# A change to a kernel

A Trainium2 kernel in raw Bass. Each change is traced through the code before it is run; then its result is given, and at the end why.

## The inputs

From the reference program:

~~~python
kernel_name = 'mk_adaln_ffn_d4_seqx_r4_0440f0'
~~~

The reference program's inputs, by name, type and shape:

~~~text
x: float32 [64, 64, 256]
itok_B_0_7: int32 [64]
condB_zX: float32 [64]
condB_zY: float32 [64]
condB_zR: float32 [64]
itok_B_0_30: int32 [64]
L0_cond_weight: float32 [8, 256, 256]
L0_cond_bias: float32 [8, 256]
L0_ffn_cn_w1: float32 [256, 256]
L0_ffn_cn_b1: float32 [256]
L0_ffn_cn_w2: float32 [256, 128]
L0_ffn_cn_b2: float32 [128]
L0_ffn_cn_w3: float32 [128, 64]
L0_ffn_cn_b3: float32 [64]
L0_ffn_cn_w4: float32 [64, 1]
L0_ffn_cn_b4: float32 [1]
L0_ffn_gc_w1: float32 [256, 128]
L0_ffn_gc_b1: float32 [128]
L0_ffn_gc_w2: float32 [128, 64]
L0_ffn_gc_b2: float32 [64]
L0_ffn_gc_w3: float32 [64, 1]
L0_ffn_gc_b3: float32 [1]
L0_ffn_adaptive_range: float32 [1]
L1_ffn_W_in: float32 [256, 1024]
L1_ffn_b_in: float32 [1024]
L1_ffn_W_out: float32 [1024, 256]
L1_ffn_b_out: float32 [256]
L2_cond_W: float32 [32, 256, 256]
L2_cond_b: float32 [32, 256]
L2_ffn_w1: float32 [256, 1024]
L2_ffn_b1: float32 [1024]
L2_ffn_w2: float32 [1024, 256]
L2_ffn_b2: float32 [256]
L3_cond_W1: float32 [256, 1024]
L3_cond_b1: float32 [1024]
L3_cond_W2: float32 [1024, 192]
L3_cond_b2: float32 [192]
L3_cond_We: float32 [8, 1024, 64]
L3_cond_be: float32 [8, 64]
L3_ffn_router_w: float32 [256, 8]
L3_ffn_router_b: float32 [8]
L3_ffn_sw1: float32 [256, 512]
L3_ffn_sb1: float32 [512]
L3_ffn_sw2: float32 [512, 256]
L3_ffn_sb2: float32 [256]
L3_ffn_rw1: float32 [8, 256, 512]
L3_ffn_rb1: float32 [8, 512]
L3_ffn_rw2: float32 [8, 512, 256]
L3_ffn_rb2: float32 [8, 256]
~~~

## The kernel

This version passes the check below. Parts that the changes do not touch are left out, as marked.

~~~python
import concourse.bass as bass
from concourse import mybir
ALU = mybir.AluOpType
ACT = mybir.ActivationFunctionType
F32 = mybir.dt.float32
F32R = mybir.dt.float32r
BF16 = mybir.dt.bfloat16
I32 = mybir.dt.int32
U32 = mybir.dt.uint32
AX = mybir.AxisListType
ds, ts = bass.ds, bass.ts
class Names(dict):
# ... lines 13 to 15 left out
BATCH, SEQ, D = 64, 64, 256
# ... lines 17 to 19 left out
NC = T // CH
BPC = CH // SEQ
# ... lines 22 to 28 left out
def segments(eng, cuts, body):
    for lo, hi in zip(cuts, cuts[1:]):
        if hi - lo == 1:
            body(lo, lo)
        else:
            with eng.Fori(lo, hi) as step:
                body(step, lo)
# ... lines 36 to 39 left out
def per_batch(ap, n=BPC):
# ... lines 41 to 68 left out
    m.base = (nc.sbuf_base + 31) // 32 * 32
# ... lines 70 to 94 left out
def prepare(nc, m, d, sem):
# ... lines 96 to 119 left out
    with nc.psum_tensor("prep_psum", [P, 5, 512], F32) as ps:
# ... lines 121 to 167 left out
        with nc.Block() as block:
# ... lines 169 to 179 left out
            def _(dve):
# ... lines 181 to 208 left out
                for name in ("cnw1", "cnw2", "cnw3", "cnw4"):
                    nc.vector.tensor_tensor(m[name + "L"][:], stage[name][:],
                                            m[name + "H"][:].bitcast(F32), ALU.subtract)
# ... lines 212 to 226 left out
def layer0(nc, m, d, sem):
# ... lines 228 to 253 left out
    with nc.psum_tensor("l0_tok", [P, CH], F32) as ps_tok, nc.psum_tensor("l0_turn", [P, CH], F32) as ps_turn, \
# ... lines 255 to 267 left out
        def _(pe):
            def pair(c, rep, q):
# ... lines 270 to 273 left out
                for b in (c * BPC + 2 * q, c * BPC + 2 * q + 1):
# ... lines 275 to 286 left out
            def body(j, rep):
# ... lines 288 to 307 left out
                if rep < NC + 2:
                    if rep >= 1:
                        pe.wait_ge(sem.g_act, j)
                    if rep < NC:
                        pe.wait_ge(sem.sums, j + 1)
                        for k in range(KD):
                            last = nc.tensor.matmul(ps_g[:, 0:BPC], gcw1[:, k], gsum[:, j % 2, ts(k, BPC)], start=k == 0, stop=k == KD - 1)
# ... lines 315 to 358 left out
            segments(pe, CUTS, body)
        @block.scalar
        def _(act):
# ... lines 362 to 366 left out
            def body(j, rep):
# ... lines 368 to 382 left out
                if rep < NC + 2:
# ... lines 384 to 390 left out
                    if rep < NC:
                        last = nc.scalar.activation(g1, ps_g[:, 0:BPC], ACT.Gelu, bias=bias(m, "gc_b1"), scale=1.0 / SEQ)
# ... lines 393 to 426 left out
            segments(act, CUTS, body)
        @block.vector
        def _(dve):
            def cond(c, rep):
                if rep >= 2:
                    dve.wait_ge(sem.g_mm, c - 1)
                for h in range(KD):
                    dve.wait_ge(sem.turn_mm, KD * c + h + 1)
                    nc.vector.tensor_tensor(by_batch(m.Y[:, h, ds(c * CH, CH)]), by_batch(ps_turn[:]),
                                            per_batch(m.cond0[:, ds(h * BATCH + c * BPC, BPC)]), ALU.add)\
# ... lines 437 to 440 left out
                for h in range(KD):
                    last = nc.vector.tensor_reduce(gsum[:, c % 2, ts(h, BPC)], by_batch(m.Y[:, h, ds(c * CH, CH)]), AX.X, ALU.add)
                last.then_inc(sem.sums, 1)
            def body(j, rep):
                upd = within(rep - 4, 0, NITEM)
                u = j - 4
                if rep < NITEM:
                    for h in range(KD):
# ... lines 449 to 451 left out
                        nc.vector.tensor_tensor(m.h1L[:, j % 2, h], m.h1F[:, h], m.h1H[:, j % 2, h].bitcast(F32),
                                                ALU.subtract).then_inc(sem.h1_low, 1)
                if upd:
# ... lines 455 to 460 left out
                    nc.vector.scalar_tensor_tensor(by_batch(m.cs[:]), by_batch(m.th[:]), sc(m, m.AMUL),
                                                   per_batch(m.coupl_b[:, ds(uc * BPC, BPC)]), ALU.mult, ALU.add)\
# ... lines 463 to 465 left out
                if within(rep - 1, 0, NITEM):
# ... lines 467 to 470 left out
                    nc.vector.tensor_tensor(m.h2L[:, i % 2], m.h2F[:], m.h2H[:, i % 2].bitcast(F32), ALU.subtract)\
                      .then_inc(sem.h2_low, 1)
                if within(rep - 2, 0, NITEM):
# ... lines 474 to 477 left out
                    nc.vector.tensor_tensor(m.h3L[:, i % 2], m.h3F[:], m.h3H[:, i % 2].bitcast(F32), ALU.subtract)\
                      .then_inc(sem.h3_low, 1)
                if within(rep - 2, 0, NC):
                    i = j - 2
                    dve.wait_ge(sem.g_act, j + 1)
                    nc.vector.tensor_scalar(m.coupl_b[:, ds(i * BPC, BPC)], tg, sc(m, m.GMUL), sc(m, m.TENTH),
# ... lines 484 to 486 left out
                if upd:
# ... lines 488 to 491 left out
                    nc.vector.tensor_tensor(m.Y[:, 1, ds(uc * CH, CH)], m.Y[:, 1, ds(uc * CH, CH)], m.t1[:], ALU.subtract)\
# ... lines 493 to 500 left out
            segments(dve, CUTS, body)
        @block.gpsimd
        def _(pool):
            def low(c, done, made, at):
                for h in range(KD):
                    pool.wait_ge(made, 2 * at + h + 1)
                    pool.tensor_tensor(m.YL[:, h, ds(c * CH, CH)], m.Y[:, h, ds(c * CH, CH)],
                                       m.YH[:, h, ds(c * CH, CH)].bitcast(F32), ALU.subtract).then_inc(done, 1)
            def body(j, rep):
                upd = within(rep - 4, 0, NITEM)
                u = j - 4
                if upd:
                    uc = u % NC
                    pool.wait_ge(sem.cs_done, u + 1)
                    if rep - 4 >= 1:
                        pool.wait_ge(sem.y_upd, 2 * u)
                    pool.tensor_tensor(m.t1[:], m.cs[:], m.Y[:, 0, ds(uc * CH, CH)], ALU.mult).then_inc(sem.t1_done, 1)
                if rep + 2 < NC:
                    low(j + 2, sem.yl_cond, sem.yh_cond, j + 2)
                if upd and rep - 4 < LAST_SPLIT:
                    low(uc, sem.yl_upd, sem.yh_upd, u)
            low(0, sem.yl_cond, sem.yh_cond, 0)
            low(1, sem.yl_cond, sem.yh_cond, 1)
            segments(pool, CUTS, body)
FF1 = 1024
KF1 = FF1 // P
def layer1(nc, m, d, sem):
# ... lines 528 to 609 left out
    with nc.psum_tensor("l1_lap", [P, 2, CH], F32) as ps_lap, nc.psum_tensor("l1_u", [P, 2, CH], F32) as ps_u, \
            nc.psum_tensor("l1_wt", [P, 2, 1024], BF16) as ps_w, nc.Block() as block:
        @block.tensor
        def _(pe):
            def body(c, rep):
                pe.wait_ge(sem.x1_sum, 2 * c + 2)
                for h in range(KD):
                    if rep >= 1:
                        pe.wait_ge(sem.du_a, 2 * c - 1 + h)
                    for k in range(KD):
                        nc.tensor.matmul(ps_lap[:, h], m.lap[:, k, ts(h, P)], m.X[:, k, ds(c * CH, CH)],
                                         start=k == 0, stop=k == KD - 1)
                    x = by_batch(m.X[:, h, ds(c * CH, CH)])
                    u = by_batch(ps_u[:, h])
                    nc.tensor.matmul(u[:, :, 1:64], m.ident[:], x[:, :, 0:63], start=True, stop=False)
                    nc.tensor.matmul(u[:, :, 1:63], m.ident[:], x[:, :, 2:64], start=False, stop=False)
                    nc.tensor.matmul(u[:, :, 0:1], m.ident[:], x[:, :, 1:2], start=False, stop=False)
                    nc.tensor.matmul(u[:, :, 0:64:63], m.ident[:], x[:, :, 1:63:61], start=False, stop=True)\
                      .then_inc(sem.lap_mm, 1)
# ... lines 629 to 637 left out
            segments(pe, [1, NC], body)
# ... lines 639 to 657 left out
        def _(dve):
# ... lines 659 to 676 left out
            def body(c, rep):
                if rep + 1 < NC:
                    add(c + 1, rep + 1)
                for h in range(KD):
                    i = 2 * c + h
                    dve.wait_ge(sem.lap_mm, i + 1)
                    nc.vector.tensor_tensor(by_batch(m.ub[:, h]), by_batch(ps_u[:, h]), per_batch(zY[:, ds(c * BPC, BPC)]), ALU.mult)
                    nc.vector.tensor_tensor(by_batch(m.ab[:, h]), by_batch(ps_lap[:, h]), per_batch(zX[:, ds(c * BPC, BPC)]), ALU.mult)\
# ... lines 685 to 707 left out
            segments(dve, [2, NC - 1, NC], body)
            dve.wait_ge(sem.w1_dve, 6)
        @block.gpsimd
        def _(pool):
            def body(c, rep):
                for h in range(KD):
                    i = 2 * c + h
                    x = by_batch(m.X[:, h, ds(c * CH, CH)])
                    pool.wait_ge(sem.x1_sum, i + 1)
                    pool.tensor_tensor(by_batch(m.cb[:, h]), x, per_batch(zR[:, ds(c * BPC, BPC)]), ALU.mult).then_inc(sem.du_c, 1)
                    pool.wait_ge(sem.du_c, 2 * i + 1)
                    at = apart(pool, c * BPC)
                    pool.tensor_tensor(by_batch(m.cb[:, h]), per_batch(m.zk[:, ds(at, BPC)]), by_batch(m.cb[:, h]),
                                       ALU.subtract).then_inc(sem.du_c, 1)
                    if rep >= 1:
                        pool.wait_ge(sem.du_done, i - 1)
                    pool.wait_ge(sem.du_c, 2 * i + 2)
                    at = apart(pool, c * CH)
                    pool.tensor_tensor(m.db[:, h], m.cb[:, h], m.X[:, h, ds(at, CH)], ALU.mult).then_inc(sem.du_d, 1)
            segments(pool, range(NC + 1), body)
    with nc.psum_tensor("l1_red", [P, CH], F32) as ps, nc.Block() as block:
        reduce_part(block, ps, m.mx1[:], SX, ISX, 1)
    with nc.psum_tensor("l1_h", [P, 4, CH], F32) as ps_h, nc.Block() as block:
        @block.tensor
        def _(pe):
            def body(c, rep):
                pe.wait_ge(sem.q_done, 2 * c + 2)
                for j in range(KF1):
                    t = c * KF1 + j
                    if rep >= 1 or j >= 4:
                        pe.wait_ge(sem.hid_act, t - 3)
                    for k in range(KD):
                        for n, q in enumerate((m.qH, m.qL)):
                            last = nc.tensor.matmul(ps_h[:, j % 4], m.w_in[:, k, ts(j, P)], q[:, c % 2, k],
                                                    start=k == 0 and n == 0, stop=k == KD - 1 and n == 1)
                    last.then_inc(sem.hid_mm, 1)
            segments(pe, [0, 1, NC], body)
        @block.scalar
        def _(act):
            def body(c, rep):
                for j in range(KF1):
                    t = c * KF1 + j
                    act.wait_ge(sem.hid_mm, t + 1)
                    t = apart(act, t)
                    nc.scalar.activation(m.hid[:, t], ps_h[:, j % 4], ACT.Gelu, bias=bias(m, "b_in", j),
                                         scale=s1[:, DEQ][:, j:j + 1]).then_inc(sem.hid_act, 1)
            segments(act, [0, NC], body)
        @block.vector
        def _(dve):
            def quantize(c, rep):
                for h in range(KD):
# ... lines 759 to 766 left out
                    nc.vector.tensor_scalar(m.qH[:, c % 2, h], t, MAGIC, None, ALU.subtract).then_inc(sem.q_dve, 1)
                    dve.wait_ge(sem.q_dve, 3 * i + 3)
                    nc.vector.scalar_tensor_tensor(m.qL[:, c % 2, h], t, MAGIC, m.qH[:, c % 2, h], ALU.subtract, ALU.subtract)\
                      .then_inc(sem.q_done, 1)
            def body(c, rep):
                if rep + 1 < NC:
                    quantize(c + 1, rep + 1)
                for j in range(KF1):
                    t = c * KF1 + j
                    dve.wait_ge(sem.hid_act, t + 1)
                    t = apart(dve, t)
                    nc.vector.tensor_reduce(m.mx2[:, ds(t, 1)], m.hid[:, t], AX.X, ALU.max, apply_absolute_value=True)\
                      .then_inc(sem.hid_max, 1)
            quantize(0, 0)
            segments(dve, [0, 1, NC - 1, NC], body)
# ... lines 782 to 784 left out
    with nc.psum_tensor("l1_o", [P, 2, KD, CH], F32) as ps_o, nc.Block() as block:
        AHEAD = 3
        @block.scalar
        def _(act):
# ... lines 789 to 798 left out
            def body(c, rep):
                for k in range(KF1):
                    t = c * KF1 + k
                    if rep < NC - 1 or k + AHEAD < KF1:
                        magic(t + AHEAD)
                    act.wait_ge(sem.g_scaled, t + 1)
                    t = apart(act, t)
                    nc.scalar.activation(m.gH[:, k % GS], m.hid[:, t], ACT.Identity).then_inc(sem.g_high, 1)
                    if rep >= 1 and k == 2:
                        result(c - 1, rep - 1)
            for t in range(AHEAD):
                magic(t)
            segments(act, range(NC + 1), body)
            result(NC - 1, NC - 1)
        def low(eng, t, k, used, done):
# ... lines 814 to 817 left out
            eng.tensor_tensor(m.gL[:, k % GS], m.hid[:, t], m.gH[:, k % GS].bitcast(F32), ALU.subtract).then_inc(done, 1)
        @block.gpsimd
        def _(pool):
# ... lines 821 to 826 left out
            def body(c, rep):
                for k in range(1, KF1, 2):
                    low(pool, c * KF1 + k, k, rep >= 1 or k >= GS, sem.g_low_odd)
                    if rep >= 1 and k == 3:
                        result(c - 1, rep - 1)
            segments(pool, [0, 1, NC], body)
            result(NC - 1, NC - 1)
        @block.vector
        def _(dve):
# ... lines 836 to 839 left out
            def body(c, rep):
                for k in range(KF1):
                    t = c * KF1 + k
                    if rep < NC - 1 or k < KF1 - 1:
                        clip(t + 1)
                    dve.wait_ge(sem.g_clip, t + 1)
                    if rep >= 1 or k >= GS:
                        dve.wait_ge(sem.g_mm1, t - GS + 1)
                    nc.vector.tensor_scalar(m.hid[:, t], m.hid[:, t], MAGIC, s1[:, WOUT_A][:, k:k + 1], ALU.subtract, ALU.mult)\
                      .then_inc(sem.g_scaled, 1)
                    if k % 2 == 1:
                        low(dve, t - 1, k - 1, rep >= 1 or k - 1 >= GS, sem.g_low)
            clip(0)
            segments(dve, [0, 1, NC - 1, NC], body)
        @block.tensor
        def _(pe):
            def body(c, rep):
                if rep >= 2:
                    pe.wait_ge(sem.o1_act, 2 * c - 2)
                for k in range(KF1):
                    t = c * KF1 + k
                    pe.wait_ge((sem.g_low, sem.g_low_odd)[k % 2], c * (KF1 // 2) + k // 2 + 1)
                    for h in range(KD):
                        for n, g in enumerate((m.gH, m.gL)):
                            last = nc.tensor.matmul(ps_o[:, c % 2, h], m.w_out[:, k, ts(h, P)], g[:, k % GS],
                                                    start=k == 0 and n == 0, stop=k == KF1 - 1 and n == 1)
                    last.then_inc(sem.g_mm1, 1)
            segments(pe, [0, 1, 2, NC], body)
def split_weights(nc, m, sem, loads, loaded, high, low):
    with nc.Block() as block:
# ... lines 870 to 875 left out
        def _(dve):
# ... lines 877 to 879 left out
            for n, (stage, _, hi, lo) in enumerate(loads):
                dve.wait_ge(high, n + 1)
                nc.vector.tensor_tensor(lo[:], stage, hi[:].bitcast(F32), ALU.subtract).then_inc(low, 1)
            dve.wait_ge(low, len(loads))
def layer2(nc, m, d, sem):
# ... lines 885 to 889 left out
    place(nc, m, "cw2", [P, BPC, KD, D], F32, W + 68 * KB)
# ... lines 891 to 904 left out
    with nc.psum_tensor("l2_tok", [P, CH], F32) as ps_tok, nc.psum_tensor("l2_turn", [P, CH], F32) as ps_turn, \
# ... lines 906 to 908 left out
        def _(sp):
            def body(c, rep):
                for b in range(BPC):
                    i = sp.value_load(m.ids2[0:1, ds(c * BPC + b, 1)], min_val=0, max_val=31)
                    if rep >= 1:
                        sp.wait_ge(sem.tok2_mm, (c - 1) * PAIRS + b // 2 + 1)
                    i = apart(sp, i)
                    sp.dma_start(m.cw2[:, b], d.c2_w[ds(i, 1)].rearrange("e (k p) o -> p (e k) o", p=P))\
                      .then_inc(sem.cw2_loaded[b], 16)
            segments(sp, [0, 1, NC], body)
        @block.tensor
        def _(pe):
# ... lines 921 to 938 left out
            def body(c, rep):
                pe.wait_ge(sem.y2_low, 2 * c + 2)
                for j in range(KF1):
                    if rep >= 1 or j >= 4:
                        pe.wait_ge(sem.h2a_act, c * KF1 + j - 3)
                    for k in range(KD):
                        last = products(nc, ps_h[:, j % 4], [w[:, k, ts(j, P)] for w in w1],
                                        [y[:, c % 2, k] for y in (m.y2H, m.y2L)], k == 0, k == KD - 1)
                    last.then_inc(sem.h2a_mm, 1)
                if rep + 1 < NC:
                    cond(c + 1, rep + 1)
                if rep >= 1:
                    pe.wait_ge(sem.x3_sum, 2 * c)
                for k in range(KF1):
                    pe.wait_ge(sem.h2a_low, c * KF1 + k + 1)
                    for h in range(KD):
                        last = products(nc, ps_o[:, h], [w[:, k, ts(h, P)] for w in w2],
                                        (m.h2H_[:, k], m.h2L_[:, k]), k == 0, k == KF1 - 1)
                    last.then_inc(sem.o2_mm, 1)
            cond(0, 0)
            segments(pe, [0, 1, NC - 1, NC], body)
        @block.scalar
        def _(act):
# ... lines 962 to 967 left out
            def body(c, rep):
                for j in range(KF1):
                    act.wait_ge(sem.h2a_mm, c * KF1 + j + 1)
                    if rep >= 1:
                        act.wait_ge(sem.o2_mm, (c - 1) * KF1 + j + 1)
                    if rep >= 1 or j >= 4:
                        act.wait_ge(sem.h2a_low, c * KF1 + j - 3)
                    nc.scalar.activation(m.h2H_[:, j], ps_h[:, j % 4], ACT.Relu, bias=bias(m, "f2_b1", j))
                    nc.scalar.activation(m.h2F_[:, j % 4], ps_h[:, j % 4], ACT.Relu, bias=bias(m, "f2_b1", j))\
                      .then_inc(sem.h2a_act, 1)
                if rep + 1 < NC:
                    cond(c + 1, rep + 1)
            cond(0, 0)
            segments(act, [0, 1, NC - 1, NC], body)
        @block.vector
        def _(dve):
# ... lines 984 to 988 left out
            def cond(c, rep):
                for h in range(KD):
# ... lines 991 to 996 left out
                    nc.vector.tensor_tensor(by_batch(m.y2F[:, h]), by_batch(ps_turn[:]),
                                            per_batch(m.cond2[:, ds(h * BATCH + c * BPC, BPC)]), ALU.add)\
# ... lines 999 to 1002 left out
                for h in range(KD):
                    dve.wait_ge(sem.y2_high, 2 * c + h + 1)
                    nc.vector.tensor_tensor(m.y2L[:, c % 2, h], m.y2F[:, h], m.y2H[:, c % 2, h].bitcast(F32), ALU.subtract)\
# ... lines 1006 to 1012 left out
            def body(c, rep):
                if rep + 1 < NC:
                    copy_x(c + 1, rep + 1)
                if rep >= 1:
                    result(c - 1, rep - 1)
                for j in range(KF1):
                    dve.wait_ge(sem.h2a_act, c * KF1 + j + 1)
                    nc.vector.tensor_tensor(m.h2L_[:, j], m.h2F_[:, j % 4], m.h2H_[:, j].bitcast(F32), ALU.subtract)\
                      .then_inc(sem.h2a_low, 1)
                if rep + 1 < NC:
                    cond(c + 1, rep + 1)
            copy_x(0, 0)
            cond(0, 0)
            segments(dve, [0, 1, NC - 1, NC], body)
# ... lines 1027 to 1031 left out
PART = 64
# ... lines 1033 to 1036 left out
def layer3_shared(nc, m, d, sem, z_rows):
    W = m.work
    for name, shape, at in (("c3w1H", [KD, FF1], 0), ("c3w1L", [KD, FF1], 8), ("w2H", [2, KF1, D], 16),
                            ("w2L", [2, KF1, D], 32),
# ... lines 1041 to 1045 left out
    place(nc, m, "we", [P, 2, KF1, PART], F32, W + 48 * KB)
# ... lines 1047 to 1071 left out
    w1, w2, sw1, sw2 = (m.c3w1H, m.c3w1L), (m.w2H, m.w2L), (m.sw1H, m.sw1L), (m.sw2H, m.sw2L)
    SHARED = D - PART
    split_weights(nc, m, sem, ((m.st3a[:], d.c3_w1.rearrange("(k p) n -> p k n", p=P), *w1),
                               (m.st3b[:], d.c3_w2.rearrange("(k p) n -> p k n", p=P), *[w[:, 0, :, 0:SHARED] for w in w2]),
                               (m.st3b[:], None, *[w[:, 1, :, 0:SHARED] for w in w2]),
# ... lines 1077 to 1080 left out
    STEPS, RANKS_READ = 25, 20
    with nc.psum_tensor("l3_h", [P, 4, CH], F32) as ps_h, nc.psum_tensor("l3_o", [P, KD, CH], F32) as ps_o, \
# ... lines 1083 to 1085 left out
        def _(sp):
            sp.dma_start(m.rw[:], d.rw.rearrange("(k p) n -> p k n", p=P)).then_inc(sem.r_loaded, 16)
            sp.dma_start(m.rb[:], d.rb.partition_broadcast(P)).then_inc(sem.r_loaded, 16)
            def body(c, rep):
                for b in range(BPC):
                    i = sp.value_load(m.ids0[0:1, ds(c * BPC + b, 1)], min_val=0, max_val=7)
                    if rep >= 1 or b >= 2:
                        sp.wait_ge(sem.we_low, c * BPC + b - 1)
                    i = apart(sp, i)
                    sp.dma_start(m.we[:, b % 2], d.we[ds(i, 1)].rearrange("e (k p) o -> p (e k) o", p=P))\
                      .then_inc(sem.we_loaded[b % 2], 16)
            segments(sp, [0, 1, NC], body)
        @block.tensor
        def _(pe):
            def body(c, rep):
# ... lines 1101 to 1104 left out
                        if j < 4:
                            if rep == 1:
                                pe.wait_ge(sem.h3a_act, KF1)
                            elif rep >= 2 and j < 2:
                                pe.wait_ge(sem.x4_sum, 2 * (c - 1))
                            elif rep >= 2:
                                pe.wait_ge(sem.sh_act, KS * (c - 1))
                        else:
                            pe.wait_ge(sem.h3a_act, c * KF1 + j - 3)
                        for k in range(KD):
                            last = products(nc, ps_h[:, j % 4], [w[:, k, ts(j, P)] for w in w1],
                                            [x[:, c % 2, k] for x in (m.x3H, m.x3L)], k == 0, k == KD - 1)
                        last.then_inc(sem.h3a_mm, 1)
                if shared:
                    pe.wait_ge(sem.z_low, 2 * c)
                    if not main:
                        pe.wait_ge(sem.x4_sum, 2 * (NC - 1))
                        pe.wait_ge(sem.sh_act, KS * (NC - 1))
                    for j in range(KS):
                        if main:
                            pe.wait_ge(sem.h3a_act, c * KF1 + j + 5)
                        for k in range(KD):
                            last = products(nc, ps_h[:, j], [w[:, k, ts(j, P)] for w in sw1],
                                            (m.zH[:, k], m.zL[:, k]), k == 0, k == KD - 1)
                        last.then_inc(sem.sh_mm, 1)
                    if rep == 1:
                        pe.wait_ge(sem.r_loaded, 32)
                    pe.wait_ge(sem.ye_act, PAIRS * c)
                    for q in range(PAIRS):
                        for k in range(KD):
                            last = nc.tensor.matmul(ps_e[:, 0, ts(q, NE)], m.zF[:, k, ts(q, P)], m.rw[:, k],
                                                    start=k == 0, stop=k == KD - 1)
                    last.then_inc(sem.r_mm, 1)
                    for g in range(2):
                        for q in range(2):
                            for h in range(KD):
                                last = nc.tensor.transpose(ps_o[:, g, ts(q * KD + h, P)], m.zF[:, h, ts(2 * g + q, P)], m.ident[:])
# ... lines 1142 to 1148 stand in the diff
                    nc.tensor.matmul(ps_e[:, 1, 0:32], m.before[:], m.hsum[:].rearrange("p q e -> p (q e)"), start=True, stop=True)
                    nc.tensor.matmul(ps_e[:, 1, 32:64], m.ones1[:], m.hsum[:].rearrange("p q e -> p (q e)"), start=True, stop=True)\
                      .then_inc(sem.rank_mm, 1)
                    second(c, main, 0)
                if main:
                    if not shared:
                        pe.wait_ge(sem.ye_act, 1)
                    turn(c, 0)
                    if shared:
                        pe.wait_ge(sem.rt_step, (c - 1) * STEPS + RANKS_READ)
                    batches(c, rep, 1)
                    batches(c, rep, 2)
                    turn(c, 1)
                    batches(c, rep, 3)
                    turn(c, 2)
                if shared:
                    second(c, main, 1)
                if main:
                    if not shared:
                        pe.wait_ge(sem.ye_act, PAIRS)
                    turn(c, 3)
            def batches(c, rep, q):
                if q >= 2:
                    pe.wait_ge(sem.ye_act, c * PAIRS + q - 1)
                for b in (2 * q, 2 * q + 1):
                    if b % 2 == 1 and q >= 2:
                        pe.wait_ge(sem.ye_act, c * PAIRS + q)
                    pe.wait_ge(sem.we_low, c * BPC + b + 1)
                    for k in range(KF1):
                        if b == 0:
                            pe.wait_ge(sem.h3a_low, c * KF1 + k + 1)
                        last = products(nc, ps_e[0:SEQ, q % 2, ts(b % 2, D)], [h[:, k, ts(b, SEQ)] for h in (m.h3aH, m.h3aL)],
                                        [w[:, b % 2, k] for w in w2], k == 0, k == KF1 - 1)
                    last.then_inc(sem.e_mm, 1)
            def second(c, main, h):
                for k in range(KS):
                    pe.wait_ge(sem.sh_low, KS * (c - 1) + k + 1)
                    if main and k == KS - 1:
                        if h == 0:
                            pe.wait_ge(sem.zt_act, 2 * c)
# ... lines 1189 to 1191 left out
                last.then_inc(sem.s2_mm, 1)
            def turn(c, q):
# ... lines 1194 to 1196 left out
                last.then_inc(sem.t3_mm, 1)
            segments(pe, CUTS, body)
        @block.scalar
        def _(act):
            def body(c, rep):
                main, shared = rep < NC, rep >= 1
                if main:
                    for j in range(KF1):
                        act.wait_ge(sem.h3a_mm, c * KF1 + j + 1)
                        if rep >= 1:
                            act.wait_ge(sem.e_mm, c * BPC)
                        if j >= 4:
                            act.wait_ge(sem.h3a_low, c * KF1 + j - 3)
                        elif rep >= 2:
                            act.wait_ge(sem.sh_low, KS * (c - 1))
                        elif rep == 1:
                            act.wait_ge(sem.h3a_low, KF1)
# ... lines 1214 to 1216 left out
                if shared:
                    for j in range(KS):
                        act.wait_ge(sem.sh_mm, KS * (c - 1) + j + 1)
                        if rep >= 2:
                            act.wait_ge(sem.s2_mm, 2 * (c - 1))
                        if main:
                            act.wait_ge(sem.h3a_low, c * KF1 + j + 5)
                        else:
                            act.wait_ge(sem.sh_low, KS * (NC - 1))
                        nc.scalar.activation(m.shH[:, j], ps_h[:, j], ACT.Gelu, bias=bias(m, "sb1", j))
                        nc.scalar.activation(m.h3aF[:, j], ps_h[:, j], ACT.Gelu, bias=bias(m, "sb1", j))\
                          .then_inc(sem.sh_act, 1)
                    for g in range(2):
                        act.wait_ge(sem.zt_mm, 2 * (c - 1) + g + 1)
                        if rep >= 2:
                            act.wait_ge(sem.scattered, 128 * (c - 1))
                        nc.scalar.copy(m.zt[:, 2 * g:2 * g + 2].rearrange("p q n -> p (q n)"), ps_o[:, g]).then_inc(sem.zt_act, 1)
                if main:
                    for q in range(PAIRS):
                        act.wait_ge(sem.e_mm, c * BPC + 2 * q + 2)
                        if rep >= 1 or q >= 2:
                            act.wait_ge(sem.t3_mm, c * PAIRS + q - 1)
                        nc.scalar.copy(m.ye[:, q % 2].rearrange("p b n -> p (b n)"), ps_e[0:SEQ, q % 2]).then_inc(sem.ye_act, 1)
            segments(act, CUTS, body)
        @block.vector
        def _(dve):
            def split_x(c, rep):
                if rep >= 2:
                    dve.wait_ge(sem.h3a_mm, (c - 1) * KF1)
                for h in range(KD):
                    nc.vector.tensor_copy(m.x3H[:, c % 2, h], m.X[:, h, ds(c * CH, CH)]).then_inc(sem.x3_high, 1)
                for h in range(KD):
# ... lines 1249 to 1259 stand in the diff
                    if rep + 1 < NC:
                        split_x(c + 1, rep + 1)
                    for j in range(KF1):
                        dve.wait_ge(sem.h3a_act, c * KF1 + j + 1)
# ... lines 1264 to 1270 stand in the diff
                        nc.vector.tensor_tensor(m.shL[:, j], m.h3aF[:, j], m.shH[:, j].bitcast(F32), ALU.subtract)\
# ... lines 1272 to 1285 stand in the diff
                    dve.wait_ge(sem.t3_mm, PAIRS * (c + 1))
                    nc.vector.tensor_scalar(m.zF[:, 0], ps_o[:, 0], bias(m, "c3_b2"), None, ALU.add).then_inc(sem.z_done, 1)
                    nc.vector.tensor_tensor(by_batch(m.zF[:, 1]), by_batch(ps_o[:, 1]), per_batch(m.cond3[:, ds(c * BPC, BPC)]),
                                            ALU.add).then_inc(sem.z_done, 1)
                    for h in range(KD):
                        dve.wait_ge(sem.z_done, 2 * c + h + 1)
                        nc.vector.tensor_copy(m.zH[:, h], m.zF[:, h]).then_inc(sem.z_high, 1)
                    for h in range(KD):
                        dve.wait_ge(sem.z_high, 2 * c + h + 1)
                        nc.vector.tensor_tensor(m.zL[:, h], m.zF[:, h], m.zH[:, h].bitcast(F32), ALU.subtract)\
                          .then_inc(sem.z_low, 1)
            n = [0]
            def step(c, i):
                i.then_inc(sem.rt_step, 1)
                n[0] += 1
                dve.wait_ge(sem.rt_step, c * STEPS + n[0])
            def route_a(c, rep):
                n[0] = 0
                rank = m.rank8[:].unsqueeze(1).broadcast_to([P, PAIRS, NE])
                biggest = m.rmax[:].broadcast_to([P, PAIRS, NE])
                def first_of_max(hot, x):
                    step(c, nc.vector.tensor_reduce(m.rmax[:], x[:], AX.X, ALU.max))
                    step(c, nc.vector.tensor_tensor(m.rtmp[:], x[:], biggest, ALU.is_equal))
                    step(c, nc.vector.tensor_tensor(m.rtmp[:], m.rtmp[:], rank, ALU.mult))
# ... lines 1310 to 1317 left out
                nc.vector.tensor_tensor(m.hsum[:], m.hac[:], m.hbc[:], ALU.add).then_inc(sem.hot_done, 1)
# ... lines 1319 to 1322 left out
            def route_b(c, rep):
                at = c * PAIRS
                dve.wait_ge(sem.rank_mm, c + 1)
# ... lines 1326 to 1332 left out
                if rep >= 1:
                    dve.wait_ge(sem.scattered, 128 * c)
                step(c, nc.vector.tensor_copy(m.posc[:], m.posf[:]))
                nc.vector.tensor_copy(m.pos[:, ds(at, PAIRS)], m.posc[:]).then_inc(sem.pos_done, 1)
                assert n[0] == STEPS, n[0]
            def result(c, h):
                dve.wait_ge(sem.s2_mm, 2 * c + h + 1)
                x = m.X[:, h, ds(c * CH, CH)]
                nc.vector.scalar_tensor_tensor(x, ps_h[:, h], bias(m, "sb2", h), x, ALU.add, ALU.add).then_inc(sem.x4_sum, 1)
            dve.wait_ge(sem.iota_done, 2)
            nc.vector.tensor_copy(m.rank8[:], m.rank8i[:]).then_inc(sem.rank_const, 1)
            nc.vector.tensor_copy(m.free_row[:], m.base_i[:]).then_inc(sem.rank_const, 1)
            dve.wait_ge(sem.r_loaded, 32)
            split_x(0, 0)
            dve.wait_ge(sem.rank_const, 2)
            segments(dve, CUTS, body)
            dve.wait_ge(sem.x4_sum, 2 * NC)
        @block.gpsimd
        def _(pool):
            pool.iota(m.rank8i[:], pattern=[[-1, NE]], base=NE, channel_multiplier=0).then_inc(sem.iota_done, 1)
            pool.iota(m.base_i[:], pattern=[[REGION, NE]], base=0, channel_multiplier=0).then_inc(sem.iota_done, 1)
            pool.memset(m.before[:], 1.0).then_inc(sem.before_done, 1)
            pool.wait_ge(sem.before_done, 1)
            pool.affine_select(out=m.before[:], in_=m.before[:], compare_op=ALU.is_gt, fill=0.0, base=0,
                               pattern=[[1, P]], channel_multiplier=-1).then_inc(sem.before_done, 1)
            def scatter(c):
                pool.wait_ge(sem.pos_done, c + 1)
                pool.wait_ge(sem.zt_act, 2 * (c + 1))
                for q in range(PAIRS):
# ... lines 1362 to 1376 stand in the diff
    for half, src, k in ((0, d.ew1, KD), (1, d.ew2, KS)):
        i = 2 * e + half
        if i >= 1:
            pool.wait_ge(sem.ew_low, i)
        pool.dma_start(m.ew[:].rearrange("p (k n) -> p k n", k=k), src[e].rearrange("(k p) n -> p k n", p=P))\
            .then_inc(sem.ew_loaded, 16)
        hi, lo = (t[:, e, ts(half, N1)] for t in (m.ewH, m.ewL))
        pool.wait_ge(sem.ew_loaded, 16 * (i + 1))
        pool.tensor_copy(hi, m.ew[:]).then_inc(sem.ew_high, 1)
        pool.wait_ge(sem.ew_high, i + 1)
        pool.tensor_tensor(lo, m.ew[:], hi.bitcast(F32), ALU.subtract).then_inc(sem.ew_low, 1)
def layer3_tables(nc, m, d, sem, z_rows):
    W = m.work
    at = W + 136 * KB
    for name, shape, dt in (("prob", [TT_, NE], F32), ("rt2", [TT_, NE], F32), ("rt", [TT_, 1], F32), ("lanef", [1], F32),
                            ("lanei", [1], I32), ("tiles", [NE], F32), ("upto", [NE], F32), ("gap", [NE], F32), ("base_f", [NE], F32),
                            ("past", [NE], F32), ("sum1", [1], F32), ("shift", [NE], F32), ("posw", [TT_, 2], F32), ("tab", [2], F32), ("lane32", [1], F32), ("tabf", [2 * P], F32),
                            ("b1raw", [HS], F32), ("b2raw", [D], F32), ("b1all", [HS], F32R), ("b2all", [D], F32R)):
        place(nc, m, name, [P] + shape, dt, at)
        at += max(32, 4 * shape[0] * (shape[1] if len(shape) > 1 else 1))
    assert at <= W + 150 * KB
    place(nc, m, "zeros", [P, D], F32, W + 150 * KB)
    place(nc, m, "b1t", [40, HS], F32R, W + 155 * KB)
    place(nc, m, "sel", [40, 4, P], F32R, W + 157 * KB)
# ... lines 1401 to 1409 left out
    with nc.psum_tensor("l3_tab", [P, CH], F32) as ps, nc.Block() as block:
# ... lines 1411 to 1430 left out
        def _(dve):
# ... lines 1432 to 1437 left out
            step(nc.vector.tensor_tensor(m.prob[:], m.logits[:], wide(m.rt), ALU.subtract))
            step(nc.vector.tensor_copy(m.base_f[:], m.base_i[:]))
            step(nc.vector.tensor_tensor(m.tiles[:], m.free_row[:], m.base_f[:], ALU.subtract))
            step(nc.vector.tensor_scalar(m.tiles[:], m.tiles[:], 1.0 / P, 0.5 - 0.5 / P, ALU.mult, ALU.add))
            step(nc.vector.tensor_scalar(m.tiles[:], m.tiles[:], MAGIC, None, ALU.add))
            step(nc.vector.tensor_scalar(m.tiles[:], m.tiles[:], MAGIC, None, ALU.subtract))
# ... lines 1444 to 1461 left out
            step(nc.vector.tensor_scalar(m.lane32[32:64, :], m.lanef[32:64, :], 32.0, None, ALU.subtract))
# ... lines 1463 to 1471 left out
            step(nc.vector.tensor_tensor(m.shift[:], m.upto[:], m.tiles[:], ALU.subtract))
            step(nc.vector.scalar_tensor_tensor(m.shift[:], m.shift[:], float(P), m.base_f[:], ALU.mult, ALU.subtract))
# ... lines 1474 to 1480 left out
            for raw, all_, t in ((m.b1raw, m.b1all, m.b1t), (m.b2raw, m.b2all, m.b2t)):
                step(nc.vector.tensor_copy(all_[0:40, :], raw[0:40, :]))
                step(nc.vector.tensor_copy(t[:], raw[0:40, :]))
                step(nc.vector.tensor_tensor(t[32:40, :], raw[32:40, :], all_[32:40, :].bitcast(F32), ALU.subtract))
# ... lines 1485 to 1498 left out
def layer3_experts(nc, m, d, sem, z_rows, e_rows):
# ... lines 1500 to 1508 left out
    def steps(eng, body):
        segments(eng, FOURS, lambda s, rep: [body(4 * s + u, 4 * rep + u, s) for u in range(4)])
    with nc.psum_tensor("ex_z", [P, CH], F32) as ps_z, nc.psum_tensor("ex_h", [P, 2, CH], F32) as ps_h, \
# ... lines 1512 to 1514 left out
        def _(sp):
# ... lines 1516 to 1521 left out
            segments(sp, [0, 1, NSLOT // 4], lambda s, rep: [rows(4 * s + u, 4 * rep + u) for u in range(4)])
# ... lines 1523 to 1563 left out
            def body(t, rep, turn):
                if rep + 1 < NSLOT:
                    turn_in(t + 1, rep + 1, turn + (rep % 4 + 1) // 4)
                if rep < NSLOT:
                    first(t, rep)
                if within(rep - 1, 0, NSLOT):
                    turn_hidden(t - 1, rep - 1)
                if within(rep - 2, 0, NSLOT):
                    second(t - 2, rep - 2)
# ... lines 1573 to 1580 left out
            def body(t, rep, turn):
                if rep < NSLOT:
                    act.wait_ge(sem.eh_mm, t + 1)
                    if rep >= 2:
                        act.wait_ge(sem.ex_mm, t - 1)
                    nc.scalar.activation(m.ehF[:, rep % 2], ps_h[:, rep % 2], ACT.Gelu).then_inc(sem.eh_act, 1)
                if within(rep - 1, 0, NSLOT):
                    i = t - 1
                    act.wait_ge(sem.ex_mm, i + 1)
                    if rep - 1 >= 2:
                        act.wait_ge(sem.eo_mm, i - 1)
                    nc.scalar.copy(m.exH[:, (rep - 1) % 2].rearrange("p k n -> p (k n)"), ps_x[:, (rep - 1) % 2]).then_inc(sem.ex_high, 1)
                if within(rep - 3, 0, NSLOT):
                    store(t - 3, rep - 3)
# ... lines 1595 to 1598 left out
        def _(dve):
            def turned(t, rep):
# ... lines 1601 to 1609 left out
                nc.vector.tensor_tensor(m.zxL[:, rep % 2].rearrange("p k n -> p (k n)"), ps_z[:, 0:D],
                                        m.zxH[:, rep % 2].rearrange("p k n -> p (k n)").bitcast(F32), ALU.subtract)\
                  .then_inc(sem.zx_low, 1)
            def body(t, rep, turn):
                if rep + 1 < NSLOT:
                    turned(t + 1, rep + 1)
                if within(rep - 1, 0, NSLOT):
                    i, r = t - 1, (rep - 1) % 2
                    dve.wait_ge(sem.ex_high, i + 1)
                    nc.vector.tensor_tensor(m.exL[:, r].rearrange("p k n -> p (k n)"), ps_x[:, r],
                                            m.exH[:, r].rearrange("p k n -> p (k n)").bitcast(F32), ALU.subtract)\
                      .then_inc(sem.ex_low, 1)
                if within(rep - 2, 0, NSLOT):
                    i, r = t - 2, (rep - 2) % 2
                    dve.wait_ge(sem.eo_mm, i + 1)
                    if rep - 2 >= 2:
                        dve.wait_ge(sem.eo_stored[r], 16 * (2 * turn + (rep % 4 - 2) // 2))
                    nc.vector.tensor_copy(m.eo[:, r], ps_o[:, r, 0:D]).then_inc(sem.eo_out, 1)
            turned(0, 0)
            steps(dve, body)
def layer3_combine(nc, m, d, sem, e_rows, out):
# ... lines 1631 to 1635 left out
    def steps(eng, body):
        segments(eng, [0, 1, TT_ // 4], lambda s, rep: [body(4 * s + u, 4 * rep + u, s) for u in range(4)])
# ... lines 1638 to 1648 left out
            def body(t, rep, turn):
                if rep >= 4:
                    act.wait_ge(sem.co_mm, t - 3)
                t = apart(act, t)
                nc.scalar.copy(m.xc[:, rep % 4], m.X[:, :, ds(t * P, P)]).then_inc(sem.co_copy, 1)
# ... lines 1654 to 1656 left out
            def body(t, rep, turn):
                pe.wait_ge(sem.co_copy, t + 1)
                if rep >= 4:
                    pe.wait_ge(sem.co_sum, 2 * (t - 3))
                for h in range(KD):
                    last = nc.tensor.transpose(ps[:, rep % 4, ts(h, P)], m.xc[:, rep % 4, h], m.ident[:])
                last.then_inc(sem.co_mm, 1)
# ... lines 1664 to 1666 left out
            def body(t, rep, turn):
                u = rep % 4
                if rep >= 4:
                    dve.wait_ge(sem.co_stored[u], 16 * turn)
                dve.wait_ge(sem.gathered[u], 32 * (turn + 1))
                dve.wait_ge(sem.co_mm, t + 1)
                c = apart(dve, t)
                nc.vector.scalar_tensor_tensor(m.res[:, u], m.ra[:, u], m.pw[:, ds(c, 1), 0:1].rearrange("p a b -> p (a b)"),
                                               ps[:, u, 0:D], ALU.mult, ALU.add).then_inc(sem.co_sum, 1)
                dve.wait_ge(sem.co_sum, 2 * t + 1)
                c = apart(dve, t)
                nc.vector.scalar_tensor_tensor(m.res[:, u], m.rbb[:, u], m.pw[:, ds(c, 1), 1:2].rearrange("p a b -> p (a b)"),
                                               m.res[:, u], ALU.mult, ALU.add).then_inc(sem.co_sum, 1)
            steps(dve, body)
        @block.sync
        def _(sp):
            def body(t, rep, turn):
                sp.wait_ge(sem.co_sum, 2 * t + 2)
                t = apart(sp, t)
                sp.dma_start(out[ds(t * P, P), :], m.res[:, rep % 4]).then_inc(sem.co_stored[rep % 4], 16)
            steps(sp, body)
            for u in range(4):
                sp.wait_ge(sem.co_stored[u], 16 * (TT_ // 4))
L0_SEMS = """rows_clear prep_pool prep_load prep_pe prep_hot prep_dve tok_mm tok_act turn_mm y_added yh_cond yl_cond yh_upd
yl_upd h1_act h1_mm h1_low h2_act h2_mm h2_low h3_act h3_mm h3_low th_act th_mm sums g_act g_mm coupl_b
cs_done t0_done t1_done y_upd""".split()
L1_SEMS = """x1_sum lap l1_const w1_loaded w1_rec w1_dve w1_scale w1_clip win_m wout_m win_q wout_q win_mm win_t lap_mm
du_a du_b du_c du_d du_done du_max q_done q_dve hid_mm hid_act hid_max g_round g_clip g_low_odd g_scaled
g_high g_low g_mm1 o1_act x2_sum""".split()
# ... lines 1696 to 1702 stand in the diff
INPUTS = {
    "xT": "x", "ids0": "itok_B_0_7", "ids2": "itok_B_0_30", "zX": "condB_zX", "zY": "condB_zY", "zR": "condB_zR",
    "c0_wT": "L0_cond_weight", "c0_b": "L0_cond_bias",
    "cn_w1": "L0_ffn_cn_w1", "cn_b1": "L0_ffn_cn_b1", "cn_w2": "L0_ffn_cn_w2", "cn_b2": "L0_ffn_cn_b2",
    "cn_w3": "L0_ffn_cn_w3", "cn_b3": "L0_ffn_cn_b3", "cn_w4": "L0_ffn_cn_w4", "cn_b4": "L0_ffn_cn_b4",
    "gc_w1": "L0_ffn_gc_w1", "gc_b1": "L0_ffn_gc_b1", "gc_w2": "L0_ffn_gc_w2", "gc_b2": "L0_ffn_gc_b2",
    "gc_w3": "L0_ffn_gc_w3", "gc_b3": "L0_ffn_gc_b3", "ar": "L0_ffn_adaptive_range",
    "w_inT": "L1_ffn_W_in", "b_in": "L1_ffn_b_in", "w_out": "L1_ffn_W_out", "b_out": "L1_ffn_b_out",
    "c2_w": "L2_cond_W", "c2_b": "L2_cond_b", "f2_w1": "L2_ffn_w1", "f2_b1": "L2_ffn_b1",
    "f2_w2": "L2_ffn_w2", "f2_b2": "L2_ffn_b2", "c3_w1": "L3_cond_W1", "c3_b1": "L3_cond_b1",
    "c3_w2": "L3_cond_W2", "c3_b2": "L3_cond_b2", "we": "L3_cond_We", "be": "L3_cond_be",
    "rw": "L3_ffn_router_w", "rb": "L3_ffn_router_b", "sw1": "L3_ffn_sw1", "sb1": "L3_ffn_sb1",
    "sw2": "L3_ffn_sw2", "sb2": "L3_ffn_sb2", "ew1": "L3_ffn_rw1", "eb1": "L3_ffn_rb1",
    "ew2": "L3_ffn_rw2", "eb2": "L3_ffn_rb2",
}
def acquire(nc, sem, names, groups=()):
    for name in names:
        sem[name] = nc.alloc_semaphore(name)
    for name, n in groups:
        sem[name] = [nc.alloc_semaphore(f"{name}{i}") for i in range(n)]
def retire(nc, sem):
    for s in list(sem.values()):
        nc.clear_and_free_semaphores(s if isinstance(s, list) else [s])
    sem.clear()
    nc.all_engine_barrier()
def build(nc, d, out):
    sem, m = Names(), Names()
# ... lines 1730 to 1737 left out
    acquire(nc, sem, L2_SEMS, (("cw2_loaded", BPC),))
# ... lines 1739 to 1769 left out
~~~

## The check

Each version is built for the chip and then run in the instruction-level simulator with its race detector on. The run must end, and the outputs must be finite and agree with the reference within bounds. A version can fail by a data race, a semaphore race, a deadlock, NaN or inf, wrong values, a read of memory that it has not written, or a refusal by the build. The simulator fills memory that was never written with NaN and refuses most reads of bytes that still belong to an earlier tile.

## Change 1, to the kernel above

~~~diff
--- before.py
+++ after.py
@@ -1142,7 +1142,7 @@
                         last.then_inc(sem.zt_mm, 1)
                 if main:
                     if rep >= 1:
-                        pe.wait_ge(sem.hot_done, c)
+                        pe.wait_ge(sem.rt_step, (c - 1) * STEPS + 1)
                     batches(c, rep, 0)
                 if shared:
                     pe.wait_ge(sem.hot_done, c)
@@ -1249,11 +1249,14 @@
                     dve.wait_ge(sem.x3_high, 2 * c + h + 1)
                     nc.vector.tensor_tensor(m.x3L[:, c % 2, h], m.X[:, h, ds(c * CH, CH)],
                                             m.x3H[:, c % 2, h].bitcast(F32), ALU.subtract).then_inc(sem.x3_low, 1)
-            def high_we(c, rep, b):
+            def split_we(c, rep, b):
                 dve.wait_ge(sem.we_loaded[b % 2], 16 * (4 * c + b // 2 + 1))
                 if rep >= 1 or b >= 2:
                     dve.wait_ge(sem.e_mm, c * BPC + b - 1)
                 nc.vector.tensor_copy(m.w2H[:, b % 2, :, SHARED:D], m.we[:, b % 2]).then_inc(sem.we_high, 1)
+                dve.wait_ge(sem.we_high, c * BPC + b + 1)
+                nc.vector.tensor_tensor(m.w2L[:, b % 2, :, SHARED:D], m.we[:, b % 2], m.w2H[:, b % 2, :, SHARED:D].bitcast(F32),
+                                        ALU.subtract).then_inc(sem.we_low, 1)
             def body(c, rep):
                 main, shared = rep < NC, rep >= 1
                 if main:
@@ -1264,7 +1267,7 @@
                         nc.vector.tensor_tensor(m.h3aL[:, j], m.h3aF[:, j % 4], m.h3aH[:, j].bitcast(F32), ALU.subtract)\
                           .then_inc(sem.h3a_low, 1)
                         if j < 2:
-                            high_we(c, rep, j)
+                            split_we(c, rep, j)
                 if shared:
                     for j in range(KS):
                         dve.wait_ge(sem.sh_act, KS * (c - 1) + j + 1)
@@ -1272,14 +1275,14 @@
                           .then_inc(sem.sh_low, 1)
                     route_a(c - 1, rep - 1)
                 if main:
-                    high_we(c, rep, 2)
-                    high_we(c, rep, 3)
+                    split_we(c, rep, 2)
+                    split_we(c, rep, 3)
                 if shared:
                     route_b(c - 1, rep - 1)
                     result(c - 1, 0)
                 if main:
                     for b in range(4, BPC):
-                        high_we(c, rep, b)
+                        split_we(c, rep, b)
                 if shared:
                     result(c - 1, 1)
                 if main:
@@ -1362,15 +1365,8 @@
                     for k in range(2):
                         pool.indirect_dma_start(z_rows, bass.IndirectOffsetOnAxis(ap=m.posc[:, q, k:k + 1], axis=0),
                                                 m.zt[:, q], None).then_inc(sem.scattered, 16)
-            def body(c, rep):
-                for b in range(BPC):
-                    if rep >= 1 and b == 6:
-                        scatter(c - 1)
-                    pool.wait_ge(sem.we_high, c * BPC + b + 1)
-                    pool.tensor_tensor(m.w2L[:, b % 2, :, SHARED:D], m.we[:, b % 2], m.w2H[:, b % 2, :, SHARED:D].bitcast(F32), ALU.subtract)\
-                      .then_inc(sem.we_low, 1)
-            segments(pool, range(NC + 1), body)
-            scatter(NC - 1)
+            for c in range(NC):
+                scatter(c)
             pool.wait_ge(sem.scattered, 128 * NC)
 N1, NW = KD * HS, KD * HS + KS * D
 def expert_weights(nc, pool, m, d, sem, e):
@@ -1696,7 +1692,7 @@
 L2_SEMS = """w2_loaded w2_high w2_low xs_copied tok2_mm tok2_act turn2_mm y2_added y2_high y2_low h2a_mm h2a_act h2a_low
 o2_mm x3_sum""".split()
 L3_SEMS = """w3_loaded w3_high w3_low r_loaded we_low x3_low h3a_act x4_sum sh_act h3a_mm z_low sh_mm ye_act r_mm z_done
-h3a_low o3_mm zt_act hot_done rank_mm rt_step e_mm sh_low s2_mm zt_mm t3_mm scattered ye_clear x3_high we_high
+h3a_low zt_act hot_done rank_mm rt_step e_mm sh_low s2_mm zt_mm t3_mm scattered x3_high we_high
 z_high pos_done iota_done rank_const before_done ew_low ew_loaded ew_high zeros_done tab_pool rt_dve rt_exp
 tab_done tab_mm eb_loaded padded zx_mm zx_low eh_act eh_mm ex_low ex_mm eo_out eo_mm ex_high zx_high
 co_sum co_mm co_copy""".split()
~~~

### Trace

1. The hunks, in order.
- PE, before `batches(c, rep, 0)`: `hot_done >= c` becomes `rt_step >= (c - 1) * STEPS + 1`. It guards `ps_e` bank 0.
- DVE: `high_we` becomes `split_we`, with an added wait on `we_high`. A subtract into `m.w2L[:, b % 2, :, SHARED:D]` increments `we_low`.
- DVE `body`: the calls for b = 0, 1, then 2, 3, then 4 up to BPC-1 are renamed, same places.
- Pool: the low half of the split is gone. `for c in range(NC): scatter(c)` replaces the segmented body and the final `scatter(NC - 1)`.
- `L3_SEMS`: `o3_mm` and `ye_clear` are dropped.

2. Numbers. `second` waits `KS * (c - 1) + k + 1`. The scatter count is 128 per chunk, being PAIRS * 2 DMAs * 16, so PAIRS = 4. BPC = 8, CH = 512, and with 64 batches NC = 8. STEPS = 25. `we_low` and `we_high` each reach 64.

3. Producers of `we_low`. Before, the Pool incremented it once per batch; now DVE does once per `split_we`. Calls per main body: j = 0, 1, then 2, 3, then 4 to 7, so 8 in order b = 0..7. The SP and PE waits count in that same order, so the arithmetic is unchanged. `we_high` still gets one increment per batch.

4. Same-engine read after write: the subtract reads `m.w2H`, just written by `tensor_copy` on the same engine. The Trainium skill (the VectorE page) says the DRAIN does not make this safe and a semaphore is needed. `dve.wait_ge(sem.we_high, c * BPC + b + 1)` is there: c=0,b=0 waits 1; c=3,b=5 waits 30; c=7,b=7 waits 64. Each value is reached exactly by the copy just issued. Closed.

5. Is `m.we[:, b % 2]` overwritten while DVE reads it? SP waits `we_low >= c * BPC + b - 1` before loading batch b. For c=0,b=2 that is 1: subtract 0 done, and its copy had completed through `we_high`. For c=1,b=0 it is 7: batch 6 split, slot 0. For c=7,b=7 it is 62: batch index 61, slot 1. Closed.
The DVE read of the load waits `we_loaded[b % 2] >= 16 * (4 * c + b // 2 + 1)`, full multiples, and the next DMA on that slot starts only after `we_low`. No count mixing.

6. Does the write to `w2L` race the PE reading batch b-2? The wait `e_mm >= c * BPC + b - 1` precedes both DVE instructions. At c=0,b=2 it is 1, after the last matmul of batch 0. At c=1,b=0 it is 7, batch 6 finished. At c=1,b=1 it is 8, batch 7 finished. For c=0, b=0 and 1 nothing has read the slot. The columns SHARED:D are disjoint from those `split_weights` fills. Closed.

7. PE reading `w2L`: `pe.wait_ge(sem.we_low, c * BPC + b + 1)`, met by the subtract for exactly b, whose completion implies the copy to `w2H`. Operand legality: both inputs and the output are SBUF tensors over 128 partitions from partition 0, the subtract is the former Pool one, and DVE may run it. Both inputs start in the same quadrant, so the quadrant hang does not arise.

8. Could moving work to DVE close a cycle? Body c >= 1:
- DVE splits 0 and 1 in the j loop: they need e_mm 8c-1 and 8c, already met because DVE ended body c-1 on `t3_mm >= PAIRS * c`.
- DVE does `sh_low`, then `route_a(c - 1)`. PE sends `r_mm` before it waits on `rt_step`, so route_a can begin.
- PE runs batches 0 and 1 with we_low 8c+1 and 8c+2, both made before route_a.
- DVE splits 2 and 3 wait e_mm 8c+1 and 8c+2: PE pair 0, which needs nothing later.
- DVE route_b needs `rank_mm`, issued by PE after `hot_done >= c`, which route_a gave. `scattered >= 128 * (c - 1)` comes from the previous body's chunk.
- PE `second(.., 0)`, `turn(c, 0)`, then `rt_step` at 25(c-1)+20, given in route_b.
- PE pair 1 needs we_low 8c+3 and 8c+4, made before route_b. DVE splits 4..7 wait e_mm 8c+3..8c+6, batches 2..5. Batches 4 and 5 need we_low 8c+5 and 8c+6, one or two splits ahead of each wait. Split 6 waits batch 4, split 7 waits batch 5.
- `result(c - 1, 1)` needs `second(.., 1)`, after pair 3, after split 7. No cycle.
Body 0 has no shared part; split 2 waits on batch 0, which needs `h3a_low` up to 8, all sent by the j loop before it.
Body 8 has no main part; PE skips `batches`.

9. Pool. `scatter(c)` waits `pos_done >= c + 1` and `zt_act >= 2 * (c + 1)`. The old code issued scatter(c-1) in body c at b == 6; the order is the same, possibly earlier. Is `posc` still stable? DVE's route_b waits `scattered >= 128 * c` before rewriting `posc`. Is `zt` stable? ACT waits `scattered >= 128 * (c - 1)` in body c, that is all chunks up to c-2, before it writes chunk c-1. Could DMAs of chunks c and c+1 share `scattered` in flight? `pos_done = c + 2` comes only after DVE saw 128 * (c + 1), so never. Each wait is at a full total. The final `pool.wait_ge(sem.scattered, 128 * NC)` stays.

10. Did the old Pool order carry anything else? Its `we_high` waits protected only the removed subtract. The setup of `before` and the iotas stays in front, so `rank_const` is unaffected.

11. The PE wait. `batches(c, rep, 0)` writes `ps_e[0:SEQ, 0, ...]`, and the router logits in `ps_e[:, 0, ts(q, NE)]` must have been read by DVE. The collision rule is per bank and quadrant, so any DVE read of bank 0 after step 1 would collide. The new count: c=1 gives 1, c=4 gives 76, c=7 gives 151. Route_a of chunk c-1 begins with rt_step at (c-1)*25, as `assert n[0] == STEPS` and `n[0] = 0` fix it, so the wait means exactly the first `step` of that chunk completed. The first step reading the logits lies in the hidden lines 1310 to 1317; of those visible in `first_of_max`, the reduce and the comparison read an argument `x[:]`, written as a whole tile, and that comparison goes to `m.rtmp`. `m.logits` is an SBUF copy later used in the tables. The natural first step is the sum with `m.rb` into SBUF. The lines are left out, so this stays open, without evidence of a later read.

12. Other things `hot_done` held back: batches 0 read `h3aH`, `h3aL` and `w2`, none touched by route_a. Bank 1 of `ps_e` is written for ranks only after the later `pe.wait_ge(sem.hot_done, c)`, which stays and also covers `hsum`. ACT's reads of bank 0 were waited by `ye_act >= PAIRS * c` ahead of `r_mm`. `rt_step` rises by DVE alone, each step waited by DVE, so no ambiguous increment exists.

13. Removed names. `o3_mm` and `ye_clear` appear in no printed use; the output matmuls use `o2_mm`, `e_mm` and `s2_mm`. The left-out lines cannot be checked.

14. Weighing. All counts, reuse waits and the progress order close. The riskiest new access is the PE write of `ps_e` bank 0 after only one routing step; the wait at `(c - 1) * STEPS + 1` closes it provided the logits are read in step 1. Otherwise it would be a bank race. The forecast is that the version passes.

Verdict before the run: it passes the check (chance of passing: 84 in 100).

### Result

The version failed with a data race.

~~~text
RaceCondition: Single-core race (core 0)
READ(before_6986) without proper synchronization with prior op WRITE(before_6986) which is Pool instruction #194, but this READ is only synchronized with Pool instructions through #192.
Prior Instruction I-10027 :  PL TensorScalarAffineSelect wait:S[before_done]>=1 out=[dt.float32@before_6986_set:[[128, 128], [1, 128]]] in=[R[Pool_zero], dt.float32@before_6986_set:[[128, 128], [1, 128]]] base=0 pattern=[[1, 128]] channel_multiplier=-1 compare_op=AluOpType.is_gt fill_value=nan  update:S[before_done]++1
Current Instruction I-7794 :  PE Matmult wait:S[hot_done]>=1 out=[dt.float32@l3_e_set+512:[[1024, 128], [1, 32]]] in=[dt.float32@hsum_6996_set:[[32, 128], [1, 32]], dt.float32@before_6986_set:[[128, 128], [1, 128]]] start_tensor_calc=True stop_tensor_calc=True tile_size=(128, 128) tile_position=(0, 0) 
~~~

## Trying a fix

The message sets PE's first rank matmul, which waits `hot_done >= 1` and reads `m.before`, against the Pool's `affine_select`, #194, which writes it. PE is ordered only after Pool #192: by program order likely the second iota, reached through DVE's `iota_done >= 2`. Before the change, `batches` waited `we_low`, which the Pool raised after `affine_select`, so that wait also ordered `before`. Moving the subtract to `split_we` makes DVE raise `we_low`; nothing then carries the Pool's later setup to PE. Step 10 checked `we_high` and missed this. PE must see both `before_done` increments, memset and `affine_select`, so count 2. Once at `rep == 1`, beside the `r_loaded` wait, precedes every read. The iota tables keep their `iota_done` and `rank_const` waits.

~~~diff
--- before.py
+++ after.py
@@ -1130,4 +1130,5 @@
                     if rep == 1:
                         pe.wait_ge(sem.r_loaded, 32)
+                        pe.wait_ge(sem.before_done, 2)
                     pe.wait_ge(sem.ye_act, PAIRS * c)
                     for q in range(PAIRS):
~~~

`before_done` reaches exactly 2, the second increment by `affine_select` itself, and the Pool needs nothing from PE to get there, so no deadlock follows. Later chunks inherit the order from PE's program order. A remaining risk is the shortened `rt_step` wait, whose logits read is left out; the run got past chunk 1's `batches(c, rep, 0)` without a report there. Left-out users of the old Pool order are a smaller risk. Chance of passing: 88 in 100.

The patched version passed the check.

The run confirms that this wait orders `affine_select` before PE's reads, with the change kept whole; the patched version was not run on a chip. It cures the fault. It holds PE's router matmuls at `rep == 1`, and all that PE issues after them, behind the Pool's setup of `before`; a place after the later `pe.wait_ge(sem.hot_done, c)` and before the matmul that reads `m.before` would also do. The run reported no race on the shortened `rt_step` wait, but the logits' read stays left out.

## Why change 1 failed

The deciding rule comes from the Trainium skill's overview: the engines are unsynchronised, so memory that two of them share needs a semaphore between writer and reader.

Before the change the Pool's `we_low` tick supplied it. By the skill's GPSIMD page, each core finishes its share of one instruction before the next, and completion needs all eight, so the tick implied the select.

On a chip the ordering is missing too: a late select would feed PE a wrong mask. Pool has all of chunk 0 to finish, so wrong output is unlikely there (not run).

The trace in hindsight. Step 10 went wrong: "Its `we_high` waits protected only the removed subtract. The setup of `before` and the iotas stays in front, so `rank_const` is unaffected." The answer that this implies, that the old Pool order carried nothing else, is false. The step looked at the waits Pool lost and took being in front on Pool's queue as enough. It did not ask who reads `m.before`, nor what Pool's lost increment of `we_low` had told PE.

Step 3 noted that `we_low` had moved from Pool to DVE, but checked only that its count and order stayed the same, not what the change of engine did to the ordering. Step 14 then named the PE write of `ps_e` bank 0 as the riskiest new access, when the unordered access was PE's read of `m.before`.

The printed code shows it: in the failing version the only printed wait on `before_done` is Pool's own, at 1, while PE reads `m.before` directly.

Step 11's open question about `ps_e` bank 0 is not a fault the check found: the patched version keeps the same `rt_step` wait and passed.

To carry over. When a semaphore's increments move from one engine to another, list every earlier write by the old engine with its readers and writers elsewhere, and every earlier read with the later writers elsewhere, and find the wait that still orders each pair. An unchanged count does not show that the ordering it carried survives.
